# A change to a kernel

A Trainium2 kernel in raw Bass. Each change is traced through the code before it is run; then its result is given, and at the end why.

## The inputs

From the reference program:

~~~python
kernel_name = 'mk_adaln_d1_jaxref_r8_e04ca5'
~~~

The reference program's inputs, by name, type and shape:

~~~text
L0_attn_x: float32 [8, 256, 256]
L0_attn_qkv_w: float32 [768, 256]
L0_attn_proj_w: float32 [256, 256]
L0_attn_proj_b: float32 [256]
L0_ffn_gate_w: float32 [16, 256]
L0_ffn_w1: bfloat16 [16, 176, 256]
L0_ffn_w2: bfloat16 [16, 256, 176]
L0_ffn_w3: bfloat16 [16, 176, 256]
L0_ffn_sw1: bfloat16 [352, 256]
L0_ffn_sw2: bfloat16 [256, 352]
L0_ffn_sw3: bfloat16 [352, 256]
L0_c: float32 [8, 256]
L0_wmod: float32 [256, 1536]
~~~

## The kernel

This version passes the check below. Parts that the changes do not touch are left out, as marked.

~~~python
from contextlib import ExitStack
import concourse.bass as bass
import numpy as np
from concourse import mybir
F32 = mybir.dt.float32
I32 = mybir.dt.int32
BF16 = mybir.dt.bfloat16
ALU = mybir.AluOpType
ACT = mybir.ActivationFunctionType
AX = mybir.AxisListType
B, N, D = 8, 256, 256
T = B * N
P = 128
C = D // P
TT = T // P
U = N // P
HEADS, HD, WIN = 32, 8, 8
QB = 16
KB = 2 * QB
GH = 8
OC = GH * HD
G = D // OC
BL = P // QB
# ... lines 24 to 26 left out
E, I, SI, TOPK = 16, 176, 352, 2
IH = I // 2
SK = -(-SI // P)
PARTS = 3
PB = 32 * PARTS
NS = (T * TOPK + E * (P - 1)) // P
RING = 4
GT = 4
# ... lines 35 to 44 stand in the diff
for _n, _k in (("ident", P), ("window", QB), ("octets", KB), ("nhalf", 2), ("rev", E), ("lane", P), ("tile", NS),
               ("turn", TOPK * TT), ("row1", 1), ("one", E)):
# ... lines 47 to 49 left out
BCW = P + U * BL * QB + 2 * P
def build(nc, x, wqkvT, projT, proj_b, cT, wmod, gateT, w13T, w2T, sw13T, sw2T, cf, cb, out):
    ctx = ExitStack()
    with ctx:
        def sb(name, shape, dt=F32):
            return ctx.enter_context(nc.sbuf_tensor(name, shape, dt))
        def sem(name):
            return ctx.enter_context(nc.semaphore(name))
# ... lines 58 to 73 left out
        staged = first_region[:, :].bitcast(BF16)
# ... lines 75 to 77 left out
        last = Region(second_region)
# ... lines 79 to 81 left out
        early.at = C * T - 11 * D
        xs = sb("xs", [P, TT, D])
# ... lines 84 to 96 left out
        modb = sb("modb", [P, 2, 3 * D])
# ... lines 98 to 109 left out
        at = C * GH * N
# ... lines 111 to 114 left out
        S = region[:, at:at + 2048].rearrange("p (u h q) -> p u h q", u=U, h=GH)
        PT = region[:, at + 2048:at + 4096].rearrange("p (u h q) -> p u h q", u=U, h=GH)
        vbd = region[:, at + 4096:at + 8192].rearrange("p (b o f) -> p b o f", o=G, f=OC)
        vbd_h = region[:, at + 4096:at + 8192].rearrange("p (b m h) -> p b m h", m=KB, h=GH)
# ... lines 119 to 125 left out
        h2 = sb("h2", [P, U, D])
        hx = sb("hx", [P, TT, D])
        gws = sb("gws", [P, C, E])
        zeros = sb("zeros", [P, D])
# ... lines 130 to 136 stand in the diff
        rtop = sb("rtop", [P, TOPK, TT])
        gatew = sb("gatew", [P, TOPK, TT])
        den = sb("den", [P, TT])
        have = sb("have", [P, E])
        tiles_of = sb("tiles_of", [P, ROUNDS + 1, E])
        behind = sb("behind", [P, ROUNDS + 1, E])
        apart = sb("apart", [P, 5, E])
        cnti = sb("cnti", [P, E], I32)
        pos = sb("pos", [P, TOPK * TT])
        posi = sb("posi", [P, 3, TOPK * TT], I32)
# ... lines 147 to 150 left out
        lane_oh = [xT[:, k, 0:T // 2].bitcast(BF16).rearrange("p (t l) -> p t l", l=P) for k in range(TOPK)]
        tile_oh = late.take("k s", (TOPK * TT, NS,), BF16)
# ... lines 153 to 160 stand in the diff
        rT = last.take("j c t", (2, C, P,))
        act_s = last.take("j w", (2, I,))
# ... lines 163 to 172 left out
        before = cbt[:, BCW - 2 * P:BCW - P]
        onesb = cbt[:, BCW - P:BCW]
        addmask = cbt[:, P:P + U * BL * QB].rearrange("p (u b t) -> p u b t", u=U, t=QB)
# ... lines 176 to 182 stand in the diff
        MB = [M[u][:, 0:C * P].rearrange("p (c t) -> p c t", c=C) for u in range(U)]
# ... lines 184 to 189 left out
        def UP(s):
            k = s % UPS
            return bank[k // 2][:, (k % 2) * 512:(k % 2) * 512 + 2 * I]
        RTP = bank[1][:, 512:512 + C * P]
        def HT(s):
# ... lines 195 to 202 stand in the diff
        hslots_t = hslots.rearrange("(s p) d -> p s d", p=P)
        yrows = nc.dram_tensor("yrows", [TOPK * T, D], F32, kind="Internal").ap()
        l2_st, l2_mv, l2_ve, l2_rs, l2_xn, l2_mu, l2_h = (sem("l2_" + n) for n in (
            "st", "mv", "ve", "rs", "xn", "mu", "h"))
# ... lines 207 to 214 stand in the diff
        ld_pb = sem("ld_pb")
        rT_p, rT_s, yo_s = (sem(n) for n in ("rT_p", "rT_s", "yo_s"))
        fetch = [sem(f"fetch{k}") for k in range(RING)]
        put = [sem(f"put{k}") for k in range(RING)]
        ld_y = [sem(f"ld_y{k}") for k in range(B)]
        f_a, f_b, f_c, f_d = (sem("f_" + n) for n in "abcd")
        ld_c, ld_w = (sem("ld_" + n) for n in ("c", "w"))
        ld_x = [sem(f"ld_x{k}") for k in range(B)]
        ld_wm = [sem(f"ld_wm{k}") for k in range(3)]
        mod_c = sem("mod_c")
        c_exp, c_den, c_inv, c_silu = (sem("c_" + n) for n in ("exp", "den", "inv", "silu"))
        mod_p, mod_r, g_sgn, g_abs, g_fin, modT_p, modT_s, mod_st, mod_ld, ld_gb = (sem(n) for n in (
            "mod_p", "mod_r", "g_sgn", "g_abs", "g_fin", "modT_p", "modT_s", "mod_st", "mod_ld", "ld_gb"))
        pads, v_z, q_e, v_w, v_e, pb_s = (sem(n) for n in ("pads", "v_z", "q_e", "v_w", "v_e", "pb_s"))
        ln_st, ln_mv, ln_ve, ln_rs, ln_xn = (sem("ln_" + n) for n in ("st", "mv", "ve", "rs", "xn"))
# ... lines 230 to 237 stand in the diff
            if not (isinstance(v, int) and v <= 0):
                eng.wait_ge(s, v)
# ... lines 240 to 249 stand in the diff
            sp.dma_start(cts[:, :, :], cT.rearrange("(c p) b -> p c b", p=P)).then_inc(ld_c, 16)
            wmod_t = wmod.rearrange("(c p) n -> p c n", p=P)
            def load_wmod(k):
                sp.dma_start(wms[:, :, k * 512:(k + 1) * 512], wmod_t[:, :, k * 512:(k + 1) * 512]).then_inc(ld_wm[k], 16)
            def load_x(b):
                sp.dma_start(xs[:, U * b:U * b + U, :], x_t[:, U * b:U * b + U, :]).then_inc(ld_x[b], 16)
# ... lines 256 to 260 left out
            sp.wait_ge(pads, 4)
            for k in range(2):
                for r in (0, WIN + N):
                    sp.dma_start(vd[k, r:r + WIN], vbd[0:WIN, 0].rearrange("p o f -> p (o f)")).then_inc(v_z, 16)
            def spread_q(b):
                wait(sp, q_s, b + 1)
                wait(sp, s_p, U * b)
                for h in range(GH):
                    sp.dma_start(qbd[h:P:GH, :, h, :], qT[h:P:GH, :, :]).then_inc(q_e, 16)
# ... lines 270 to 285 left out
            sp.wait_ge(v_z, 16 * 4)
            values_out(0)
            sp.wait_ge(g_fin, 1)
            sp.dma_start(moddram, modrow[:, :]).then_inc(mod_st, 16)
            values_in(0)
            load_x(2)
            sp.wait_ge(mod_st, 16)
# ... lines 293 to 302 left out
            sp.dma_start(gbb[:, :, :], bass.AP(moddram.tensor, moddram.offset + 5 * D,
                                               [[0, P], [6 * D, B], [1, D]])).then_inc(ld_gb, 16)
            def load_rows(s):
# ... lines 306 to 312 stand in the diff
                load_rows(s)
            y_t = yrows.rearrange("(k b u p) d -> b p k u d", k=TOPK, u=U, p=P)
            sp.wait_ge(y_p, NS)
            for k in range(RING):
                sp.wait_ge(put[k], 16 * len(range(k, NS, RING)))
            for b in range(B):
                for k in range(TOPK):
                    sp.dma_start(yk[:, k, U * b:U * b + U, :], y_t[b, :, k]).then_inc(ld_y[b], 16)
            out_t = out.rearrange("(b u p) d -> b p u d", u=U, p=P)
            for b in range(B):
                sp.wait_ge(f_d, b + 1)
                sp.dma_start(out_t[b], xs[:, U * b:U * b + U, :]).then_inc(st_out, 16)
            sp.wait_ge(st_out, 16 * B)
        @block.gpsimd
        def _(gp):
            gp.memset(pb[:, :], 0.0).then_inc(pads, 1)
            gp.memset(kT[:, :, :], 0.0).then_inc(pads, 1)
            gp.wait_ge(c_silu, 1)
# ... lines 331 to 336 stand in the diff
            gp.memset(tiles_of[:, 0], 0.0)
            gp.memset(behind[:, 0], 0.0)
            gp.memset(apart[:, 4], 0.0).then_inc(pads, 1)
            def load_shared():
                gp.dma_start(sw13[:, :, :], sw13T).then_inc(ld_sw, 16)
                gp.dma_start(sw2[:, :, :], sw2T).then_inc(ld_sw, 16)
            def load_second(k):
                for e in range(0, E, E // 2):
                    gp.dma_start(w2[:, k, e:e + E // 2, :], w2T[:, k, e:e + E // 2, :]).then_inc(ld_w2, 16)
            gp.wait_ge(ld_w, 64)
            def rstd1(b):
                wait(gp, ln_ve, b + 1)
                gp.tensor_tensor(rstd[:, :], ve[:, :], nhalf, ALU.pow).then_inc(ln_rs, 1)
            def rstd2(b):
                wait(gp, l2_ve, b + 1)
                gp.tensor_tensor(rstd2s[:, :], ve2[:, :], nhalf, ALU.pow).then_inc(l2_rs, 1)
            def modulated(b):
                wait(gp, l2_xn, b + 1)
                wait(gp, mod_ld, 16 * (b + 1))
                gp.tensor_tensor(h2[:, :, :], h2[:, :, :],
                                 modb[:, b % 2, 2 * D:3 * D].unsqueeze(1).to_broadcast([P, U, D]), ALU.mult).then_inc(l2_mu, 1)
# ... lines 358 to 396 stand in the diff
                wait(gp, yo_s, s + 1)
                gp.indirect_dma_start(yrows, bass.IndirectOffsetOnAxis(ap=sloti[:, s:s + 1], axis=0),
                                      yo[:, s % RING, :], None, bounds_check=TOPK * T - 1,
                                      oob_is_err=False).then_inc(put[s % RING], 16)
            for s in range(NS):
                give(s)
            for b in range(B):
                gp.wait_ge(f_b, b + 1)
                v = yk[:, 0, U * b:U * b + U, :]
                gp.tensor_tensor(v, v, gbb[:, b, :].unsqueeze(1).to_broadcast([P, U, D]),
                                 ALU.mult).then_inc(f_c, 1)
        @block.scalar
        def _(act):
# ... lines 410 to 441 left out
            def turned_h(b):
                wait(act, xT_p, b + 1)
                if b == 0:
                    act.wait_ge(mod_st, 16)
                for u in range(U):
                    t = U * b + u
                    last = act.activation(xT[:, :, t * P:(t + 1) * P], MB[u], ACT.Copy)
                last.then_inc(xT_s, 1)
            def gate_exp(b):
                wait(act, lg_p, b + 1)
                act.activation(score[:, U * b:U * b + U, :], LG, ACT.Exp, scale=-1.0).then_inc(lg_s, 1)
            def exponent(it, u):
                n = U * it + u
                wait(act, pt_p, n + 1)
                wait(act, z_p, n - U + 1)
                act.activation(PT[:, u].rearrange("p h q -> p (h q)"), SP[u][:, :], ACT.Exp).then_inc(pt_s, 1)
            def main(it, first, after):
# ... lines 459 to 465 left out
                if after:
                    keep_v(it + 1)
# ... lines 468 to 476 stand in the diff
                    act.wait_ge(mod_p, 3)
                    act.dma_start(staged[:, :], w13T[:, 0:STAGE]).then_inc(ld_ew, 16)
# ... lines 479 to 483 left out
            def silu_g(n):
                p = SI - (SK - 1) * P if n % SK == SK - 1 else P
                wait(act, su_p, n + 1)
                wait(act, su_m, n - 1)
                act.activation(act_g[0:p, n % 2, :], SA(n)[0:p], ACT.Silu).then_inc(su_s, 1)
            w13f = region[:, 0:C * E * SI]
            def widen(at, n, k, of):
                m = n // of
# ... lines 492 to 510 stand in the diff
            def silu(s):
                wait(act, up_p, s + 1)
                wait(act, hid_s, s - 1)
# ... lines 514 to 518 left out
            def result(s):
                wait(act, y_p, s + 1)
                wait(act, put[s % RING], 16 * (s // RING))
                act.activation(yo[:, s % RING, :], YP(s), ACT.Copy).then_inc(yo_s, 1)
            silu(0)
            silu(1)
            for s in range(NS):
                turned_hidden(s)
                if s + 2 < NS:
                    silu(s + 2)
# ... lines 529 to 540 stand in the diff
                for u in range(U):
# ... lines 542 to 548 left out
                dve.tensor_scalar(ve[:, :], mv[:, :, 1], EPS, None, ALU.add).then_inc(ln_ve, 1)
# ... lines 550 to 591 left out
            def by_window(it, u):
                n = U * it + u
                wait(dve, s_p, n + 1)
                wait(dve, pt_p, n - U + 1)
                dve.tensor_tensor(S[:, u].rearrange("p h (b t) -> p h b t", t=QB),
                                  SP[u][:, :].rearrange("p (b h t) -> p h b t", b=BL, h=GH),
                                  window.unsqueeze(1).unsqueeze(1).to_broadcast([P, GH, BL, QB]), ALU.mult).then_inc(s_m, 1)
            def less_maximum(it, u):
# ... lines 600 to 602 left out
                dve.tensor_reduce(mx[:, u], sv, AX.X, ALU.max).then_inc(s_mx, 1)
                wait(dve, s_mx, n + 1)
                dve.tensor_tensor(S[:, u].rearrange("p h (o j) -> p (h o) j", j=KB), sv,
# ... lines 606 to 615 stand in the diff
                n = U * it + u
                wait(dve, pr_p, n + 1)
                wait(dve, mod_ld, 16 * (it + 1))
                dve.tensor_tensor(ao[:, u], SP[u][:, 512:512 + D], modb[:, it % 2, 0:D], ALU.mult).then_inc(ga_s, 1)
                wait(dve, ga_s, n + 1)
                dve.tensor_tensor(xs[:, n, :], xs[:, n, :], ao[:, u], ALU.add).then_inc(x1_s, 1)
            def ln2_stats(it):
                wait(dve, x1_s, U * it + U)
# ... lines 624 to 631 left out
                dve.tensor_scalar(ve2[:, :], mv2[:, :, 1], EPS, None, ALU.add).then_inc(l2_ve, 1)
            def ln2_apply(it):
                wait(dve, l2_rs, it + 1)
                wait(dve, l2_h, it)
# ... lines 636 to 638 left out
                last.then_inc(l2_xn, 1)
            links = [0]
            def link(ins):
# ... lines 642 to 679 stand in the diff
                link(dve.tensor_tensor(new, tiles_of[:, r + 1], tiles_of[:, r], ALU.subtract))
# ... lines 681 to 727 stand in the diff
                dve.wait_ge(pb_s, 2 * k - 1)
# ... lines 729 to 736 left out
                last.then_inc(pb_s, 1)
# ... lines 738 to 751 stand in the diff
                link(dve.tensor_scalar(posi[:, 1], posi[:, 0], P - 1, None, ALU.bitwise_and))
# ... lines 753 to 759 stand in the diff
                link(dve.tensor_tensor(tile_oh[:, :, :], tileno.unsqueeze(1).to_broadcast([P, TK, NS]),
                                       posf[:, 1].unsqueeze(2).to_broadcast([P, TK, NS]), ALU.is_equal))
                dve.tensor_tensor(val[:, :, 0], tile_oh[:, :, :], turn.unsqueeze(2).to_broadcast([P, TK, NS]), ALU.mult)
# ... lines 763 to 768 stand in the diff
                link(dve.tensor_scalar(slot[:, 3], slot[:, 1], 0.0, float(NONE), ALU.is_equal, ALU.mult))
                dve.scalar_tensor_tensor(sloti[:, :], slot[:, 2], -1.0, slot[:, 3], ALU.add, ALU.add).then_inc(who_s, 1)
            def times_b(n):
                p = SI - (SK - 1) * P if n % SK == SK - 1 else P
                g, f = divmod(n, SK)
                wait(dve, su_s, n + 1)
                wait(dve, sy_p, GT * (g - 1))
                dve.tensor_tensor(hid_g[0:p, g % 2, f, :], act_g[0:p, n % 2, :], SB(n)[0:p], ALU.mult).then_inc(su_m, 1)
            def base(t):
                wait(dve, sy_p, t + 1)
                dve.tensor_tensor(yg[:, t % 2, :], YP(t), gbb[:, t // U, :], ALU.mult).then_inc(sy_s, 1)
                wait(dve, sy_s, t + 1)
                dve.tensor_tensor(xs[:, t, :], xs[:, t, :], yg[:, t % 2, :], ALU.add).then_inc(sh_s, 1)
            def bases(g):
                for t in range(GT * g, GT * g + GT):
                    base(t)
# ... lines 785 to 819 stand in the diff
                dve.tensor_copy(rT[:, s % 2].rearrange("p c t -> p (c t)"), RTP).then_inc(rT_s, 1)
            def hidden(s):
                wait(dve, silu_s, s + 1)
                wait(dve, ht_p, s - 1)
# ... lines 824 to 829 stand in the diff
            rows_turned(1)
            hidden(0)
            rows_turned(2)
            for s in range(NS):
                if s + 1 < NS:
# ... lines 835 to 850 stand in the diff
            def modulate(j):
                pe.wait_ge(ld_wm[j], 16)
                o = bank[j // 2][0:B, (j % 2) * 512:(j % 2 + 1) * 512]
# ... lines 854 to 862 left out
            def turn_x(b):
                wait(pe, ln_xn, b + 1)
                wait(pe, k_s, b)
                wait(pe, xT_s, b - 2)
                wait(pe, lg_s, b - 2)
# ... lines 868 to 917 left out
            def turn_p(it, u):
# ... lines 919 to 921 left out
                last.then_inc(pt_p, 1)
            def times_v(it, u):
                n = U * it + u
# ... lines 925 to 943 stand in the diff
                wait(pe, o_s, n + 1)
# ... lines 945 to 950 left out
                last.then_inc(pr_p, 1)
            def turn_h(b):
                wait(pe, l2_h, b + 1)
                wait(pe, k_s, min(b + 3, B))
# ... lines 955 to 960 stand in the diff
                last.then_inc(xT_p, 1)
            def gate(b):
# ... lines 963 to 968 left out
                        last = pe.matmul(LG[:, u], xT[:, c, t * P:(t + 1) * P], gws[:, c, :], start=c == 0, stop=c == C - 1)
# ... lines 970 to 986 stand in the diff
                turn_p(it, 0)
# ... lines 988 to 995 stand in the diff
                    make_v(it + 1)
# ... lines 997 to 1017 left out
            def up_shared(n):
                g, f = divmod(n, SK)
                p = SI - (SK - 1) * P if f == SK - 1 else P
                wait(pe, su_m, n - 1)
                for half, o in enumerate((SA(n), SB(n))):
                    for c in range(C):
                        last = pe.matmul(o[0:p], sw13[:, c, half * SI + f * P:half * SI + f * P + p],
                                         xT[:, c, g * GT * P:(g + 1) * GT * P], start=c == 0, stop=c == C - 1)
                last.then_inc(su_p, 1)
            def down_shared(g):
                wait(pe, su_m, SK * (g + 1))
                for i in range(GT):
                    wait(pe, sy_s, GT * g + i - 1)
                    for f in range(SK):
                        p = SI - (SK - 1) * P if f == SK - 1 else P
                        last = pe.matmul(YP(i), hid_g[0:p, g % 2, f, i * P:(i + 1) * P], sw2[0:p, f, :],
                                         start=f == 0, stop=f == SK - 1)
                    last.then_inc(sy_p, 1)
            def sitters():
                pe.wait_ge(val_s, 1)
                for k in range(TOPK * TT):
                    last = pe.matmul(sitting, lane_oh[k // TT][:, k % TT, :], val[:, k].rearrange("p v s -> p (v s)"),
                                     start=k == 0, stop=k == TOPK * TT - 1)
                last.then_inc(slot_p, 1)
            pe.wait_ge(ld_sw, 32)
# ... lines 1043 to 1067 stand in the diff
                for c in range(C):
                    last = pe.transpose(RTP[:, c * P:(c + 1) * P], rows[:, s % RING, c * P:(c + 1) * P], ident)
                last.then_inc(rT_p, 1)
            held = [pe.alloc_register(f"expert_of_tile{k}") for k in range(RING)]
# ... lines 1072 to 1079 stand in the diff
                wait(pe, rT_s, s + 1)
                wait(pe, hid_s, s - UPS + 1)
# ... lines 1082 to 1085 left out
            def turn_hidden(s):
                wait(pe, hid_s, s + 1)
# ... lines 1088 to 1091 left out
            def down(s):
                wait(pe, ht_s, s + 1)
                wait(pe, yo_s, s - 1)
                for k in range(2):
# ... lines 1096 to 1103 stand in the diff
            load_experts(0)
            turn_rows(1)
# ... lines 1106 to 1108 left out
            for s in range(NS):
                turn_hidden(s)
                if s + 2 < NS:
                    if (s + 2) % RING == 0:
                        load_experts((s + 2) // RING)
                    up(s + 2)
# ... lines 1115 to 1122 stand in the diff
    import ml_dtypes
    import concourse.bacc as bacc
# ... lines 1125 to 1148 left out
    cb[:, P:P + U * BL * QB] = np.tile(np.where(ok, 0.0, -1e30).reshape(KB, -1), (G, 1))
# ... lines 1150 to 1183 left out
~~~

## The check

Each version is built for the chip and then run in the instruction-level simulator with its race detector on. The run must end, and the outputs must be finite and agree with the reference within bounds. A version can fail by a data race, a semaphore race, a deadlock, NaN or inf, wrong values, a read of memory that it has not written, or a refusal by the build. The simulator fills memory that was never written with NaN and refuses most reads of bytes that still belong to an earlier tile.

## Change 1, to the kernel above

~~~diff
--- before.py
+++ after.py
@@ -35,10 +35,11 @@
 GROUPS = TT // GT
 STAGE = 2 * C * 6 * D
 REST = C * E * SI - STAGE
-RB = 2
-RT = RB * U
-ROUNDS = B // RB
-ZEROED = 3
+ROUND = (0, TT - 3 * U, TT)
+ROUNDS = len(ROUND) - 1
+MOST = max(z - a for a, z in zip(ROUND, ROUND[1:]))
+ZEROED = 6
+AHEAD = 2
 NONE = 8192
 FC = {}
 _w = 0
@@ -130,7 +131,7 @@
         sw13 = sb("sw13", [P, C, 2 * SI])
         sw2 = sb("sw2", [P, SK, D])
         score = sb("score", [P, TT, E])
-        cand = sb("cand", [P, RT, E])
+        cand = sb("cand", [P, MOST, E])
         oh = sb("oh", [P, TOPK, TT, E])
         ohb = sb("ohb", [P, TT + 1, E], BF16)
         top = sb("top", [P, TOPK, TT])
@@ -153,8 +154,6 @@
         val = late.take("k v s", (TOPK * TT, 2, NS,), BF16)
         owner = late.take("s e", (NS, E,))
         slot = sb("slot", [P, 4, NS])
-        rank = sb("rank", [P, RT, E])
-        near = sb("near", [P, RT, E])
         sloti = sb("sloti", [P, NS], I32)
         expert = sb("expert", [P, NS + 2], I32)
         rows = last.take("j d", (RING, D,))
@@ -176,7 +175,7 @@
         bank = [ctx.enter_context(nc.psum_tensor(f"bank{i}", [P, 1024], F32)) for i in range(4)]
         SP = [bank[0], bank[1]]
         ZP = [bank[2][:, u * 512:u * 512 + D].rearrange("p (c t) -> p c t", c=C) for u in range(U)]
-        SM = [SP[u][:, 0:D].rearrange("p (c t) -> p c t", c=C) for u in range(U)]
+        SM = [bank[2][:, u * 512 + D:u * 512 + 2 * D].rearrange("p (c t) -> p c t", c=C) for u in range(U)]
         M0 = bank[3][:, 0:512]
         M1 = bank[3][:, 512:1024]
         M = [M0, M1]
@@ -195,8 +194,8 @@
             return bank[2][0:IH, (s % 2) * 512:(s % 2) * 512 + 2 * P].rearrange("p (k t) -> p k t", t=P)
         def YP(s):
             return bank[3][:, (s % 2) * 512:(s % 2) * 512 + D]
-        ranks = bank[2][:, 768:768 + (RT + 1) * E]
-        sitting = bank[2][:, 0:2 * NS]
+        ranks = M0[:, C * P:C * P + (MOST + 1) * E]
+        sitting = bank[2][:, 512:512 + 2 * NS]
         vd = nc.dram_tensor("vd", [2, PADN, D], F32, kind="Internal").ap()
         moddram = nc.dram_tensor("moddram", [B, 6 * D], F32, kind="Internal").ap()
         hslots = nc.dram_tensor("hslots", [NS * P, D], F32, kind="Internal").ap()
@@ -207,8 +206,8 @@
         xT_p, xT_s, lg_p, lg_s = (sem(n) for n in ("xT_p", "xT_s", "lg_p", "lg_s"))
         ld_g, ld_sw, ld_w2, ld_ew, w_s = (sem(n) for n in ("ld_g", "ld_sw", "ld_w2", "ld_ew", "w_s"))
         su_p, su_s, su_m, sy_p, sy_s, sh_s = (sem("s" + n) for n in ("u_p", "u_s", "u_m", "y_p", "y_s", "h_s"))
-        rt, ohb_s, rank_p, rank_s, pos_s, row_w = (sem(n) for n in (
-            "rt", "ohb_s", "rank_p", "rank_s", "pos_s", "row_w"))
+        rt, ohb_s, rank_p, rank_s, pos_s, gate_s, row_w = (sem(n) for n in (
+            "rt", "ohb_s", "rank_p", "rank_s", "pos_s", "gate_s", "row_w"))
         row_z = sem("row_z")
         val_s, slot_p, who_s, exp_s = (sem(n) for n in ("val_s", "slot_p", "who_s", "exp_s"))
         up_p, silu_s, hid_s, ht_p, ht_s, y_p = (sem("m_" + n) for n in ("up", "silu", "hid", "ht", "hts", "y"))
@@ -230,8 +229,8 @@
         hT_p, hT_s, q_p, q_s, k_p, k_s, v_p, v_s = (sem(n) for n in (
             "hT_p", "hT_s", "q_p", "q_s", "k_p", "k_s", "v_p", "v_s"))
         s_p, s_m, st_p, s_mx, s_sub = (sem("s_" + n) for n in ("p", "m", "t", "mx", "sub"))
-        pt_p, pt_s, sm_p, z_p, z_r, o_s, pr_p, ga_s, x1_s = (sem(n) for n in (
-            "pt_p", "pt_s", "sm_p", "z_p", "z_r", "o_s", "pr_p", "ga_s", "x1_s"))
+        pt_p, pt_s, z_p, z_r, o_s, pr_p, ga_s, x1_s = (sem(n) for n in (
+            "pt_p", "pt_s", "z_p", "z_r", "o_s", "pr_p", "ga_s", "x1_s"))
         st_out = sem("st_out")
         block = ctx.enter_context(nc.Block())
         def wait(eng, s, v):
@@ -240,10 +239,6 @@
         def over(main):
             for it in range(B):
                 main(it, it == 0, min(2, B - 1 - it))
-        def round_at(it):
-            return (it - 3) // 2 if it >= 3 and it % 2 == 1 else None
-        def rounds_by(it):
-            return max(0, (it - 1) // 2)
         x_t = x.rearrange("(t p) d -> p t d", p=P)
         @block.sync
         def _(sp):
@@ -306,7 +301,7 @@
                 if s == 0:
                     sp.wait_ge(row_w, 16 * TOPK * TT)
                 if s == 0:
-                    sp.wait_ge(sy_p, TT)
+                    sp.wait_ge(su_m, SK * AHEAD)
                 wait(sp, rT_p, s - RING + 1)
                 sp.dma_start(rows[:, s % RING, :], hslots[P * s:P * s + P]).then_inc(fetch[s % RING], 16)
             for s in range(NS):
@@ -331,6 +326,7 @@
             gp.memset(qbd, 0.0).then_inc(pads, 1)
             gp.memset(vbd, 0.0).then_inc(pads, 1)
             gp.memset(ones_row[:, :], 1.0)
+            gp.memset(ohb[:, :, :], 0.0).then_inc(pads, 1)
             gp.memset(zeros[:, :], 0.0).then_inc(pads, 1)
             gp.memset(expert[:, :], 0)
             gp.memset(have[:, :], 0.0)
@@ -358,39 +354,35 @@
                 wait(gp, l2_mu, b + 1)
                 gp.tensor_tensor(hx[:, U * b:U * b + U, :], h2[:, :, :],
                                  modb[:, b % 2, D:2 * D].unsqueeze(1).to_broadcast([P, U, D]), ALU.add).then_inc(l2_h, 1)
-            def place_rows(i):
-                r, q = divmod(i, TOPK * RT)
-                k, t = divmod(q, RT)
+            def place_rows(r, i):
                 if i == 0:
-                    gp.wait_ge(row_z, 16 * ZEROED)
-                wait(gp, pos_s, r + 1)
-                at = posi[:, 0, k * TT + r * RT + t:k * TT + r * RT + t + 1]
-                gp.indirect_dma_start(hslots, bass.IndirectOffsetOnAxis(ap=at, axis=0),
-                                      hx[:, r * RT + t, :], None).then_inc(row_w, 16)
+                    gp.wait_ge(pos_s, r + 1)
+                k, t = divmod(i, ROUND[r + 1] - ROUND[r])
+                t += ROUND[r]
+                gp.indirect_dma_start(hslots, bass.IndirectOffsetOnAxis(ap=posi[:, 0, k * TT + t:k * TT + t + 1], axis=0),
+                                      hx[:, t, :], None).then_inc(row_w, 16)
             def main(it, first, after):
-                i = (it - 3) * TOPK * U
                 if not first:
                     modulated(it - 1)
-                if i >= 0:
-                    place_rows(i)
                 if after > 1:
                     rstd1(it + 2)
                 if it == 0:
                     load_shared()
                 elif it < 3:
                     load_second(it - 1)
-                if i >= 0:
-                    place_rows(i + 1)
-                    place_rows(i + 2)
+                if after == 0:
+                    gp.wait_ge(row_z, 16 * ZEROED)
+                    for i in range(FIRST):
+                        place_rows(0, i)
                 rstd2(it)
-                if i >= 0:
-                    place_rows(i + 3)
+            FIRST = 4
             rstd1(0)
             rstd1(1)
             over(main)
-            modulated(B - 1)
-            for i in range((B - 3) * TOPK * U, B * TOPK * U):
-                place_rows(i)
+            for i in range(FIRST, TOPK * ROUND[1]):
+                place_rows(0, i)
+            for i in range(TOPK * (ROUND[2] - ROUND[1])):
+                place_rows(1, i)
             def give(s):
                 if s == 0:
                     gp.wait_ge(who_s, 2)
@@ -468,9 +460,9 @@
                 if not first:
                     turned_h(it - 1)
                     gate_exp(it - 1)
+                if it == 0:
+                    act.wait_ge(pads, 7)
                 if it < ZEROED:
-                    if it == 0:
-                        act.wait_ge(pads, 6)
                     a, z = it * NS // ZEROED, (it + 1) * NS // ZEROED
                     act.dma_start(hslots_t[:, a:z], zeros[:, :].unsqueeze(1).to_broadcast([P, z - a, D])).then_inc(row_z, 16)
                 if it == 1:
@@ -492,19 +484,17 @@
                 act.activation(w13f[:, at + k * m:at + (k + 1) * m], staged[:, k * m:(k + 1) * m],
                                ACT.Copy).then_inc(w_s, 1)
             silu_g(0)
+            turned_h(B - 1)
             silu_g(1)
-            turned_h(B - 1)
             gate_exp(B - 1)
             silu_g(2)
             act.wait_ge(z_p, TT)
             act.wait_ge(ld_ew, 16)
-            for n in range(3, SK * GROUPS):
+            for n in range(3, SK * AHEAD):
                 silu_g(n)
-                if n < 7:
-                    widen(0, STAGE, n - 3, 4)
-                if n == 7:
-                    act.wait_ge(w_s, 4)
-                    act.dma_start(staged[:, 0:REST], w13T[:, STAGE:]).then_inc(ld_ew, 16)
+                widen(0, STAGE, n - 3, 3)
+            act.wait_ge(w_s, 3)
+            act.dma_start(staged[:, 0:REST], w13T[:, STAGE:]).then_inc(ld_ew, 16)
             act.wait_ge(ld_ew, 32)
             for k in range(4):
                 widen(STAGE, REST, k, 4)
@@ -529,12 +519,20 @@
                 if s > 0:
                     result(s - 1)
             result(NS - 1)
-            for b in range(B):
+            def scaled_y(b):
                 act.wait_ge(ld_y[b], 16 * TOPK)
+                if b == 0:
+                    act.wait_ge(gate_s, 1)
                 for u in range(U):
                     last = act.activation(yk[:, 0, U * b + u], yk[:, 0, U * b + u], ACT.Copy,
                                           scale=gatew[:, 0, U * b + u:U * b + u + 1])
                 last.then_inc(f_a, 1)
+            for n in range(SK * AHEAD, SK * GROUPS):
+                silu_g(n)
+                if n >= SK * AHEAD + 2:
+                    scaled_y(n - SK * AHEAD - 2)
+            for b in range(SK * (GROUPS - AHEAD) - 2, B):
+                scaled_y(b)
         @block.vector
         def _(dve):
             def stats(xt, k):
@@ -606,10 +604,9 @@
                                   mx[:, u, :].unsqueeze(2).to_broadcast([P, NBLK, KB]), ALU.subtract).then_inc(s_sub, 1)
             def over_sum(it, u):
                 n = U * it + u
-                wait(dve, sm_p, n + 1)
+                wait(dve, z_p, n + 1)
                 dve.reciprocal(rsum[:, u], SM[u]).then_inc(z_r, 1)
                 wait(dve, z_r, n + 1)
-                wait(dve, z_p, n + 1)
                 wait(dve, pr_p, n - U + 1)
                 dve.tensor_tensor(OT[:, u], ZP[u], rsum[:, u], ALU.mult).then_inc(o_s, 1)
             def residual(it, u):
@@ -642,38 +639,36 @@
                 links[0] += 1
                 ins.then_inc(rt, 1)
                 dve.wait_ge(rt, links[0])
-            TK = TOPK * TT
-            def pick(k, a, z):
+            def chances(r):
+                a, z = ROUND[r], ROUND[r + 1]
+                dve.wait_ge(lg_s, z // U)
+                link(dve.tensor_scalar(score[:, a:z], score[:, a:z], 1.0, None, ALU.add))
+                link(dve.reciprocal(score[:, a:z], score[:, a:z]))
+            def pick(k, r):
+                a, z = ROUND[r], ROUND[r + 1]
                 n = [P, z - a, E]
+                left = cand[:, 0:z - a]
                 revb = rev.unsqueeze(1).to_broadcast(n)
                 link(dve.tensor_reduce(top[:, k, a:z], score[:, a:z], AX.X, ALU.max))
-                link(dve.tensor_tensor(cand[:, :, :], score[:, a:z], top[:, k, a:z].unsqueeze(2).to_broadcast(n),
-                                       ALU.is_equal))
-                link(dve.tensor_tensor(cand[:, :, :], cand[:, :, :], revb, ALU.mult))
-                link(dve.tensor_reduce(rtop[:, k, a:z], cand[:, :, :], AX.X, ALU.max))
+                link(dve.tensor_tensor(left, score[:, a:z], top[:, k, a:z].unsqueeze(2).to_broadcast(n), ALU.is_equal))
+                link(dve.tensor_tensor(left, left, revb, ALU.mult))
+                link(dve.tensor_reduce(rtop[:, k, a:z], left, AX.X, ALU.max))
                 link(dve.tensor_tensor(oh[:, k, a:z], rtop[:, k, a:z].unsqueeze(2).to_broadcast(n), revb, ALU.is_equal))
                 if k == 0:
                     link(dve.scalar_tensor_tensor(score[:, a:z], oh[:, 0, a:z], -2.0, score[:, a:z], ALU.mult, ALU.add))
-            def choose(r):
-                a, z = r * RT, (r + 1) * RT
-                dve.wait_ge(lg_s, RB * (r + 1))
-                link(dve.tensor_scalar(score[:, a:z], score[:, a:z], 1.0, None, ALU.add))
-                link(dve.reciprocal(score[:, a:z], score[:, a:z]))
-                for k in range(TOPK):
-                    pick(k, a, z)
+            def chosen(r):
+                a, z = ROUND[r], ROUND[r + 1]
                 dve.tensor_tensor(ohb[:, a:z, :], oh[:, 0, a:z], oh[:, 1, a:z], ALU.add).then_inc(ohb_s, 1)
             def ranked(r):
-                if r == 0:
-                    dve.wait_ge(pads, 6)
+                a, z = ROUND[r], ROUND[r + 1]
+                n = z - a
                 dve.wait_ge(rank_p, r + 1)
-                link(dve.tensor_tensor(rank[:, :, :], ranks[:, 0:RT * E].rearrange("p (t e) -> p t e", e=E),
-                                       have[:, :].unsqueeze(1).to_broadcast([P, RT, E]), ALU.add))
-                dve.tensor_tensor(have[:, :], have[:, :], ranks[:, RT * E:(RT + 1) * E], ALU.add).then_inc(rank_s, 1)
+                link(dve.tensor_tensor(score[:, a:z], ranks[:, 0:n * E].rearrange("p (t e) -> p t e", e=E),
+                                       have[:, :].unsqueeze(1).to_broadcast([P, n, E]), ALU.add))
+                dve.tensor_tensor(have[:, :], have[:, :], ranks[:, n * E:(n + 1) * E], ALU.add).then_inc(rank_s, 1)
                 dve.wait_ge(rank_s, r + 1)
-            def placed(r):
-                a, z = r * RT, (r + 1) * RT
-                n = [P, RT, E]
-                new, shift, diff, keep, last_shift = (apart[:, q] for q in range(5))
+            new, shift, diff, keep, last_shift = (apart[:, q] for q in range(5))
+            def new_tiles(r):
                 link(dve.tensor_scalar(cnti[:, :], have[:, :], float(P - 1), None, ALU.add))
                 link(dve.tensor_scalar(cnti[:, :], cnti[:, :], P.bit_length() - 1, None, ALU.arith_shift_right))
                 link(dve.tensor_copy(tiles_of[:, r + 1], cnti[:, :]))
@@ -681,47 +676,59 @@
                 link(dve.tensor_tensor_scan(behind[:, r + 1], one, new, behind[:, r, E - 1:E], ALU.mult, ALU.add))
                 link(dve.tensor_tensor(shift, behind[:, r + 1], tiles_of[:, r + 1], ALU.subtract))
                 link(dve.tensor_tensor(diff, last_shift, shift, ALU.subtract))
-                link(dve.scalar_tensor_tensor(near[:, :, :], rank[:, :, :], 1.0 / P,
+            def placed(r):
+                a, z = ROUND[r], ROUND[r + 1]
+                n = [P, z - a, E]
+                rank, near = score[:, a:z], cand[:, 0:z - a]
+                link(dve.scalar_tensor_tensor(near, rank, 1.0 / P,
                                               tiles_of[:, r].unsqueeze(1).to_broadcast(n), ALU.mult, ALU.is_lt))
-                link(dve.tensor_tensor(near[:, :, :], near[:, :, :], diff.unsqueeze(1).to_broadcast(n), ALU.mult))
-                link(dve.tensor_tensor(near[:, :, :], near[:, :, :], shift.unsqueeze(1).to_broadcast(n), ALU.add))
-                link(dve.scalar_tensor_tensor(near[:, :, :], near[:, :, :], float(P), rank[:, :, :], ALU.mult, ALU.add))
+                link(dve.tensor_tensor(near, near, diff.unsqueeze(1).to_broadcast(n), ALU.mult))
+                link(dve.tensor_tensor(near, near, shift.unsqueeze(1).to_broadcast(n), ALU.add))
+                link(dve.scalar_tensor_tensor(near, near, float(P), rank, ALU.mult, ALU.add))
                 link(dve.tensor_tensor(oh[:, :, a:z], oh[:, :, a:z],
-                                       near[:, :, :].unsqueeze(1).to_broadcast([P, TOPK, RT, E]), ALU.mult))
+                                       near.unsqueeze(1).to_broadcast([P, TOPK, z - a, E]), ALU.mult))
                 pos_r = pos[:, :].rearrange("p (k t) -> p k t", k=TOPK)[:, :, a:z]
                 link(dve.tensor_reduce(pos_r, oh[:, :, a:z], AX.X, ALU.add))
                 dve.tensor_copy(posi[:, 0].rearrange("p (k t) -> p k t", k=TOPK)[:, :, a:z], pos_r).then_inc(pos_s, 1)
                 link(dve.scalar_tensor_tensor(keep, new, 0.0, diff, ALU.is_gt, ALU.mult))
                 link(dve.tensor_tensor(last_shift, last_shift, keep, ALU.subtract))
-            def gates():
-                link(dve.tensor_tensor(den[:, :], top[:, 0], top[:, 1], ALU.add))
-                link(dve.reciprocal(den[:, :], den[:, :]))
-                dve.tensor_tensor(gatew[:, :, :], top[:, :, :], den[:, :].unsqueeze(1).to_broadcast([P, TOPK, TT]),
-                                  ALU.mult)
             def main(it, first, after):
+                if after == 0:
+                    ranked(0)
                 less_maximum(it, 0)
                 by_window(it, 1)
-                r = round_at(it)
                 if not first:
                     ln2_apply(it - 1)
-                if r is not None:
-                    choose(r)
                 less_maximum(it, 1)
                 if after > 1:
                     ln1_stats(it + 2)
-                if r is not None:
-                    ranked(r)
+                elif after == 1:
+                    chances(0)
+                    pick(0, 0)
+                else:
+                    new_tiles(0)
                 over_sum(it, 0)
-                if r is not None:
-                    placed(r)
                 if after > 1:
                     ln1_apply(it + 2)
+                elif after == 1:
+                    pick(1, 0)
+                    chosen(0)
+                else:
+                    placed(0)
                 residual(it, 0)
                 over_sum(it, 1)
                 if after:
                     by_window(it + 1, 0)
                 residual(it, 1)
                 ln2_stats(it)
+            def modulated(b):
+                dve.wait_ge(l2_xn, b + 1)
+                dve.wait_ge(mod_ld, 16 * (b + 1))
+                dve.tensor_tensor(h2[:, :, :], h2[:, :, :],
+                                  modb[:, b % 2, 2 * D:3 * D].unsqueeze(1).to_broadcast([P, U, D]), ALU.mult).then_inc(l2_mu, 1)
+                dve.wait_ge(l2_mu, b + 1)
+                dve.tensor_tensor(hx[:, U * b:U * b + U, :], h2[:, :, :],
+                                  modb[:, b % 2, D:2 * D].unsqueeze(1).to_broadcast([P, U, D]), ALU.add).then_inc(l2_h, 1)
             dve.wait_ge(ld_pb, 16 * PARTS)
             dve.tensor_copy(pb3[:, :], pb[:, :]).then_inc(pb_s, 1)
             for k in range(1, PARTS):
@@ -738,14 +745,20 @@
             by_window(0, 0)
             over(main)
             ln2_apply(B - 1)
+            modulated(B - 1)
+            TK = TOPK * TT
+            def gates():
+                link(dve.tensor_tensor(den[:, :], top[:, 0], top[:, 1], ALU.add))
+                link(dve.reciprocal(den[:, :], den[:, :]))
+                dve.tensor_tensor(gatew[:, :, :], top[:, :, :], den[:, :].unsqueeze(1).to_broadcast([P, TOPK, TT]),
+                                  ALU.mult).then_inc(gate_s, 1)
             def owners(r):
                 link(dve.tensor_tensor(owner[:, :, :], tileno.unsqueeze(2).to_broadcast([P, NS, E]),
                                        behind[:, r + 1].unsqueeze(1).to_broadcast([P, NS, E]), ALU.is_ge))
-                link(dve.tensor_reduce(slot[:, 2 + r % 2], owner[:, :, :], AX.X, ALU.add))
-                if r > 0:
-                    link(dve.tensor_tensor(slot[:, 2 + r % 2], slot[:, 2], slot[:, 3], ALU.add))
+                link(dve.tensor_reduce(slot[:, 2 + r], owner[:, :, :], AX.X, ALU.add))
             def owned():
-                link(dve.tensor_copy(expert[:, 1:NS + 1], slot[:, 2 + (ROUNDS - 1) % 2]))
+                link(dve.tensor_tensor(slot[:, 2], slot[:, 2], slot[:, 3], ALU.add))
+                link(dve.tensor_copy(expert[:, 1:NS + 1], slot[:, 2]))
                 dve.tensor_scalar(expert[:, 1:NS + 1], expert[:, 1:NS + 1], E - 1, None, ALU.bitwise_and).then_inc(exp_s, 1)
             def lanes():
                 dve.wait_ge(pos_s, ROUNDS)
@@ -753,7 +766,7 @@
                 link(dve.tensor_scalar(posi[:, 2], posi[:, 0], P.bit_length() - 1, None, ALU.arith_shift_right))
                 link(dve.tensor_copy(posf[:, :, :], posi[:, 1:3]))
             def lane_onehot(k):
-                wait(dve, su_p, SK * GROUPS // 2)
+                wait(dve, su_p, SK * AHEAD)
                 dve.tensor_tensor(lane_oh[k], lane.unsqueeze(1).to_broadcast([P, TT, P]),
                                   posf[:, 0, k * TT:(k + 1) * TT].unsqueeze(2).to_broadcast([P, TT, P]), ALU.is_equal)
             def tile_onehot():
@@ -763,6 +776,7 @@
                 dve.tensor_scalar(val[:, :, 1], tile_oh[:, :, :], row1, None, ALU.mult).then_inc(val_s, 1)
             def who():
                 dve.wait_ge(slot_p, 1)
+                dve.wait_ge(exp_s, 1)
                 dve.tensor_copy(slot[:, 0:2], sitting.rearrange("p (k s) -> p k s", k=2)).then_inc(who_s, 1)
                 dve.wait_ge(who_s, 1)
                 link(dve.scalar_tensor_tensor(slot[:, 2], slot[:, 0], float(P), slot[:, 1], ALU.mult, ALU.add))
@@ -785,35 +799,28 @@
             dve.wait_ge(ld_gb, 16)
             times_b(0)
             times_b(1)
+            chances(1)
+            pick(0, 1)
+            pick(1, 1)
+            chosen(1)
             times_b(2)
-            choose(ROUNDS - 1)
+            ranked(1)
+            new_tiles(1)
+            placed(1)
             times_b(3)
-            ranked(ROUNDS - 1)
-            placed(ROUNDS - 1)
+            owners(0)
+            owners(1)
+            owned()
             times_b(4)
             lanes()
+            gates()
             times_b(5)
             bases(0)
-            times_b(6)
-            owners(0)
+            lane_onehot(0)
             bases(1)
-            times_b(7)
-            owners(1)
-            lane_onehot(0)
-            times_b(8)
             lane_onehot(1)
-            times_b(9)
-            bases(2)
-            owners(2)
-            times_b(10)
-            owners(3)
-            owned()
             tile_onehot()
-            times_b(11)
-            bases(3)
-            dve.wait_ge(exp_s, 1)
             who()
-            gates()
             def rows_turned(s):
                 wait(dve, rT_p, s + 1)
                 wait(dve, up_p, s - 1)
@@ -824,6 +831,7 @@
                 dve.tensor_tensor(hid[:, s % 2, :], act_s[:, s % 2, :], UP(s)[:, I:2 * I], ALU.mult).then_inc(hid_s, 1)
             def finish(b):
                 dve.wait_ge(f_c, b + 1)
+                dve.wait_ge(sh_s, U * b + U)
                 v = xs[:, U * b:U * b + U, :]
                 dve.tensor_tensor(v, v, yk[:, 0, U * b:U * b + U, :], ALU.add).then_inc(f_d, 1)
             rows_turned(0)
@@ -835,16 +843,45 @@
                     hidden(s + 1)
                 if s + 3 < NS:
                     rows_turned(s + 3)
-            for b in range(B):
+            def combine(b):
                 dve.wait_ge(f_a, b + 1)
                 for u in range(U):
                     k = U * b + u
                     last = dve.scalar_tensor_tensor(yk[:, 0, k], yk[:, 1, k], gatew[:, 1, k:k + 1], yk[:, 0, k],
                                                     ALU.mult, ALU.add)
                 last.then_inc(f_b, 1)
-                if b:
-                    finish(b - 1)
-            finish(B - 1)
+            for k in range(RING):
+                dve.wait_ge(put[k], 16 * len(range(k, NS, RING)))
+            times_b(6)
+            times_b(7)
+            times_b(8)
+            combine(0)
+            times_b(9)
+            combine(1)
+            finish(0)
+            times_b(10)
+            combine(2)
+            finish(1)
+            times_b(11)
+            combine(3)
+            finish(2)
+            combine(4)
+            finish(3)
+            base(8)
+            base(9)
+            combine(5)
+            base(10)
+            base(11)
+            finish(4)
+            combine(6)
+            finish(5)
+            base(12)
+            combine(7)
+            base(13)
+            finish(6)
+            base(14)
+            base(15)
+            finish(7)
         @block.tensor
         def _(pe):
             pe.wait_ge(c_silu, 1)
@@ -925,19 +962,16 @@
                 wait(pe, pt_s, n + 1)
                 wait(pe, v_e, 16 * G * (it + 1))
                 wait(pe, o_s, n - U + 1)
+                for b in range(BL):
+                    for h in range(GH):
+                        r, c = h % G, h // G
+                        pe.matmul(ZP[u][KB * r:KB * (r + 1), c, b * QB:(b + 1) * QB],
+                                  vbd_h[:, BL * u + b, :, h], PT[:, u, h, b * QB:(b + 1) * QB],
+                                  start=True, stop=True, skip_group_check=True)
                 for h in range(GH):
                     r, c = h % G, h // G
                     last = pe.matmul(SM[u][KB * r:KB * (r + 1), c, :], octets, PT[:, u, h, :],
                                      start=True, stop=True, skip_group_check=True)
-                last.then_inc(sm_p, 1)
-                if u == 1:
-                    wait(pe, rank_s, rounds_by(it))
-                for b in range(BL):
-                    for h in range(GH):
-                        r, c = h % G, h // G
-                        last = pe.matmul(ZP[u][KB * r:KB * (r + 1), c, b * QB:(b + 1) * QB],
-                                         vbd_h[:, BL * u + b, :, h], PT[:, u, h, b * QB:(b + 1) * QB],
-                                         start=True, stop=True, skip_group_check=True)
                 last.then_inc(z_p, 1)
             def project(it, u):
                 n = U * it + u
@@ -955,6 +989,7 @@
                 wait(pe, v_s, min(b + 3, B))
                 wait(pe, xT_s, b)
                 wait(pe, lg_s, b)
+                wait(pe, rank_s, b - B + 3 if b < B - 1 else 0)
                 for u in range(U):
                     for c in range(C):
                         last = pe.transpose(MB[u][:, c, :], hx[:, U * b + u, c * P:(c + 1) * P], ident)
@@ -970,17 +1005,21 @@
                 last.then_inc(lg_p, 1)
             def count(r):
                 pe.wait_ge(ohb_s, r + 1)
-                a = r * RT
-                pe.matmul(ranks[:, 0:RT * E], before, ohb[:, a:a + RT, :].rearrange("p t e -> p (t e)"),
+                pe.wait_ge(k_s, B)
+                a, z = ROUND[r], ROUND[r + 1]
+                n = z - a
+                pe.matmul(ranks[:, 0:n * E], before, ohb[:, a:z, :].rearrange("p t e -> p (t e)"),
                           start=True, stop=False, skip_group_check=True)
-                for t in range(RT):
-                    last = pe.matmul(ranks[:, (t + 1) * E:(RT + 1) * E].rearrange("p (t e) -> p t e", e=E), onesb,
-                                     ohb[:, a + t, :].unsqueeze(1).to_broadcast([P, RT - t, E]), start=False,
-                                     stop=t == RT - 1, skip_group_check=True)
+                for t in range(n):
+                    last = pe.matmul(ranks[:, (t + 1) * E:(n + 1) * E].rearrange("p (t e) -> p t e", e=E), onesb,
+                                     ohb[:, a + t, :].unsqueeze(1).to_broadcast([P, n - t, E]), start=False,
+                                     stop=t == n - 1, skip_group_check=True)
                 last.then_inc(rank_p, 1)
             def main(it, first, after):
                 if after:
                     turn_x(it + 1)
+                else:
+                    count(0)
                 scores(it, 1)
                 if after:
                     make_q(it + 1)
@@ -988,8 +1027,6 @@
                 turn_s(it, 1)
                 if after:
                     make_k(it + 1)
-                if round_at(it) is not None:
-                    count(round_at(it))
                 times_v(it, 0)
                 turn_p(it, 1)
                 if after:
@@ -1043,25 +1080,18 @@
             pe.wait_ge(ga_s, TT)
             up_shared(0)
             up_shared(1)
-            up_shared(2)
             turn_h(B - 1)
             gate(B - 1)
+            up_shared(2)
+            count(1)
             up_shared(3)
             up_shared(4)
-            count(ROUNDS - 1)
             up_shared(5)
             pe.wait_ge(lg_s, B)
-            down_shared(0)
-            up_shared(6)
-            down_shared(1)
-            up_shared(7)
-            up_shared(8)
-            up_shared(9)
-            down_shared(2)
-            up_shared(10)
-            up_shared(11)
+            pe.wait_ge(rank_s, ROUNDS)
+            for g in range(AHEAD):
+                down_shared(g)
             sitters()
-            down_shared(3)
             def turn_rows(s):
                 wait(pe, fetch[s % RING], 16 * (s // RING + 1))
                 wait(pe, rT_s, s)
@@ -1072,8 +1102,7 @@
             later = [pe.alloc_register(f"expert_of_late_tile{k}") for k in range(RING)]
             experts = [None] * NS
             def load_experts(i):
-                regs = (held, later)[i % 2]
-                regs = regs[:NS - RING * i]
+                regs = (held, later)[i % 2][:NS - RING * i]
                 pe.reg_load(regs, expert[0:1, 1 + RING * i:1 + RING * i + len(regs)])
                 experts[RING * i:RING * i + len(regs)] = [pe.snap(r, min_val=0, max_val=E - 1) for r in regs]
             def up(s):
@@ -1096,8 +1125,8 @@
                     last = pe.matmul(YP(s), hT2[0:IH, s % 2, k, :], w2[:, k, bass.ds(experts[s], 1), :],
                                      start=k == 0, stop=k == 1)
                 last.then_inc(y_p, 1)
-            pe.wait_ge(su_m, SK * GROUPS)
-            pe.wait_ge(w_s, 8)
+            pe.wait_ge(su_m, SK * AHEAD)
+            pe.wait_ge(w_s, 7)
             pe.wait_ge(ld_w2, 64)
             pe.wait_ge(exp_s, 1)
             turn_rows(0)
@@ -1115,8 +1144,14 @@
                 if s + 3 < NS:
                     turn_rows(s + 3)
                 if s == 0:
-                    pe.wait_ge(sh_s, TT)
+                    pe.wait_ge(sh_s, GT * AHEAD)
                 down(s)
+            pe.wait_ge(hid_s, NS)
+            for n in range(SK * AHEAD, SK * GROUPS):
+                up_shared(n)
+            pe.wait_ge(yo_s, NS)
+            for g in range(AHEAD, GROUPS):
+                down_shared(g)
 _OUT = (B, N, D)
 def kernel(**inputs):
     import numpy as np
~~~

### Trace

1. Diff in order.
- Constants: rounds become (0, 10, 16), so ROUNDS=2 and MOST=10; ZEROED=6, AHEAD=2.
- `cand` grows to 10 tiles; `rank` and `near` go.
- `SM` moves from SP to bank[2] columns 256:512 and 768:1024. `ranks` moves to M0 256:432, `sitting` to bank[2] 512:606.
- `gate_s` added, `sm_p` removed, `round_at`/`rounds_by` removed.
- SP: first row fetch waits `su_m` 6 instead of `sy_p` 16.
- Pool: `ohb` memset, `place_rows(r, i)`, last `modulated` removed.
- ACT: `pads` 7, turned_h(7) moved, three widens, late silu_g and scaled_y.
- DVE: routing split over iterations 6 and 7, own `modulated(7)`, owners/gates moved, late shared groups.
- PE: ZP before SM, `count` moved, waits in turn_h, shared groups 2 and 3 after the experts.

2. Constants: TT=16, U=2, SK=3, GROUPS=4, NS=47. `ranks` needs (10+1)*16=176 columns from 256, ending at 432 inside the 512 of M0. Round 1 needs 112. `cand` adds 6*16*4=384 bytes, and two [P,4,16] tensors of 256 bytes go, so space falls.

3. `pads`: pb, kT, qbd, vbd, ohb, zeros, apart make 7. SP's wait for 4 still means the first four; ACT waits 7. Is `have` initialised before DVE reads it in ranked(0)? The wait on pads 6 is gone, but its memset precedes rstd1(0) on Pool, and DVE's ln1 apply needs those rstd results. A completed later Pool instruction implies that each core finished its earlier share. The same chain orders the `ohb` memset before chosen(0).

4. SM beside ZP. Each matmul there has start=True. The Trainium skill's PSUM page says first_mm clears bits and not data, and nothing accumulates, so ZP survives. `z_p` follows both. over_sum waits `z_p`, reads SM, waits `z_r`, reads ZP, then raises `o_s`; times_v two units later waits `o_s`, so PE never writes the bank during the DVE reads. PT reuse waits `z_p`, which covers the SM reads too.

5. count(0) in M0, PE main(7). It waits ohb_s 1 and k_s 8. Could ACT still read MB of block 5 there? gate(5) reads xT, and the wait for xT_s sits in left-out lines; gate precedes count in issue order if it belongs to main(6). turn_h(5) already waited k_s 8 and v_s 8. LG's bank stands in a left-out line; if it were M0, gate_exp(5) would have no printed order against count(0). That remains an open risk. For count(1), DVE's chances(1) waits lg_s 8 before ohb_s 2, which closes it wherever LG is.

6. Who may write M0 before ranked(0) reads it? turn_h(6) waits rank_s 7-1-8+3=1. turn_h(7) comes later. down_shared(0) writes YP in bank 3 and now waits rank_s 2. Nothing else in main(7) with after=0 makes q, k or v. Accumulation: the first matmul clears the bank's bits, the onesb matmuls add, and block n (first touched with start=False) overwrites because its bit is clear. With n=6 the last t=5 targets columns 96:112. Correct.

7. Deadlock in main(7)? DVE's ranked(0) stands ahead of less_maximum(7,0). PE reaches count(0) after main(6), whose printed needs come from DVE main(6), by_window(7,0) included. Pool's modulated(6) needs ln2_apply(6), before placed(0). Pool then waits row_z 96 and pos_s 1; placed(0) needs z_p 15. rstd2(7) follows and serves ln2_apply(7). No cycle.

8. Routing values. ranked writes ranks into score[a:z] after pick has finished with it; near reuses cand. new_tiles(r) leaves shift and diff in `apart`, unaltered until placed(r). keep and last_shift update afterwards. owners(0), owners(1) put counts in slot 2 and 3; owned adds and masks with 15. A round-1 tile counts 16+e, masked to e. who() waits exp_s before overwriting slot 2.

9. DVE modulated(7): l2_mu and l2_h now get their eighth increment from DVE. ln2_apply(7) waits l2_h 7, so all seven Pool increments have landed and waits for 8 are unambiguous. hx tiles 14, 15 reach the placement DMAs through pos_s 2, which follows lg_s 8, which follows turn_h(7) and l2_h 8.

10. place_rows: round 0 gives 4+16=20, round 1 gives 12, total 32, so row_w reaches 512. Only i=0 waits on each round, enough for a program-ordered issuer. The zero fill is complete by row_z 96, and its six slices cover 0:47.

11. Row fetch. su_m 6 no longer orders sy_p 16 or sitters. Does `rows` overlap something? It is the first take of `last`, columns 0:1024, over second_region; what else lives there is left out. DVE's wait on all puts before times_b(6) suggests hid_g lies over yo, and su_m 6 would close an overlap with act_g, 2*512=1024. The layout fits but is not printed.

12. Shared prefix. ACT: silu_g(0), turned_h(7), silu_g(1), gate_exp(7), silu_g(2). PE: up 0, 1, turn_h(7), gate(7), up 2 (su_m 1), count(1), up 3 (su_m 2). DVE: times_b(0), (1), then lg_s 8 and ohb_s 2 before times_b(2). All satisfiable. ranked(1) waits rank_p 2 before times_b(3), and count(1) precedes up 3. Widening: 3 pieces of 2048 plus 4 of 1280 make w_s 7; the REST load waits w_s 3.

13. lane_oh covers xT columns 0:1024, waits su_p 6; groups 0 and 1 used exactly 0:1023. Groups 2 and 3 read 1024:2047, untouched by the one-hots. `sitting` in 512:606 is copied by who() before any hidden(1), on which turn_hidden(1) depends.

14. Late part. PE waits hid_s 47, so UP and RTP are consumed. DVE waits all puts, so yo and hT2 are finished before times_b(6). up(9) needs su_m 8; silu_g(9) needs su_m 8, given by times_b(7). ACT does silu_g(8), scaled_y(0); DVE does times_b(8), combine(0). The pattern holds through silu_g(11), scaled_y(3), times_b(11), combine(3); scaled_y(4..7) follow. times_b(9) wants sy_p 8, already there. gate_s is raised before the expert loop.

15. down_shared(2): yo_s 47 frees YP; i=2 wants sy_s 9 from base(8). down_shared(3): su_m 12, and base(11) through base(15) supply the rest. finish(4) needs sh_s 10 after bases 8 to 11; finish(6) needs 14 after base(13); finish(7) needs 16. Pool's f_b, f_c chain has no reverse dependency. yk's placement against xT is left out; printed lines show no overlap.

16. Forecast: nothing printed yields a fault. The riskiest new access is `ranks` in M0, closed against transposes by `wait(pe, rank_s, b - B + 3 ...)` and against YP by `pe.wait_ge(rank_s, ROUNDS)`. A data race through an unseen overlay (rows, or LG's bank) ranks next. A pass is expected.

Verdict before the run: it passes the check (chance of passing: 77 in 100).

### Result

The version passed the check. It also gave the right result on a Trainium2 chip.

## Why change 1 passed

A near version failed with a data race:

~~~text
RaceCondition: Single-core race (core 0)
READ(xs) without proper synchronization with prior op WRITE(xs) which is DVE instruction #482, but this READ is only synchronized with DVE instructions through #481.
Prior Instruction I-2515 : DVE TensorTensor wait:S[sy_s]>=12 out=[dt.float32@xs_set+2816:[[4096, 128], [1, 256]]] in=[dt.float32@xs_set+2816:[[4096, 128], [1, 256]], dt.float32@second_region_set+4352:[[7680, 128], [1, 256]]] op=AluOpType.add  update:S[sh_s]++1
[cut]
~~~

From that version to this one:

~~~diff
--- before.py
+++ after.py
@@ -832,4 +832,5 @@
             def finish(b):
                 dve.wait_ge(f_c, b + 1)
+                dve.wait_ge(sh_s, U * b + U)
                 v = xs[:, U * b:U * b + U, :]
                 dve.tensor_tensor(v, v, yk[:, 0, U * b:U * b + U, :], ALU.add).then_inc(f_d, 1)
~~~

The rule comes from the message and the VectorE page: DVE program order alone does not make a same-engine read safe after a write; a wait or an explicit drain is needed.

Change 1 moves `base(8)` to `base(15)` to the tail, in between the `finish` calls. `base(11)` writes xs tile 11, and `finish(5)`, which reads tiles 10 and 11, follows after `finish(4)` and `combine(6)`. The new line `dve.wait_ge(sh_s, U * b + U)` requires 12 there, exactly the increment of `base(11)`.

Without it, `f_c` at 6 proves only that `combine(5)` is done, and that was issued before `base(10)`. The near version's message fits: the prior write is at xs+2816 = 11*256, after `sy_s>=12`, updating `sh_s`. The read is synchronized only through #481, likely the multiply into `yg`. The message does not name the reader; `finish(5)` is likely. By the same reasoning `finish(6)` and `finish(7)` would lack cover for tiles 13 and 15 (not run).

In the earlier passing kernel all bases preceded the experts, and `pe.wait_ge(sh_s, TT)` stood before the first `down`. The chain through `y_p`, the stores, `ld_y`, `f_a`, `f_b` and `f_c` then covered every `finish`.

The trace in hindsight. Step 15 decided it: it counts `sh_s` 10, 14 and 16 against the bases, but never says that without that wait the xs read is unordered. It omits `finish(5)`, the likely reader.

Step 15 is false in "base(11) through base(15) supply the rest": `down_shared(3)` waits `sy_s` 11, 12, 13 and 14, supplied by `base(10)` to `base(13)`.

Step 16 named `ranks` in M0 as riskiest; the near version broke in `finish`.

Steps 5, 11 and 15 leaned on left-out lines for LG's bank, the overlays of `rows` and `yo`, and `yk`. The pass shows no race reported there; the chip run shows a right result only.

To carry over. When DVE work that updates a buffer is moved close before a later DVE read of that buffer, check that a wait reaches the last update's own increment or that of a later DVE compute instruction, or that an explicit drain stands between; a chain through other engines may start before that update.
